# A change to a kernel

A Trainium2 kernel in raw Bass. Each change is traced through the code before it is run; then its result is given, and at the end why.

## The inputs

From the reference program:

~~~python
kernel_name = 'mk_adaln_d2_jaxref_r8_ca90e5'
~~~

The reference program's inputs, by name, type and shape:

~~~text
L0_attn_hidden_states: float32 [8, 256, 128]
L0_attn_Wq: float32 [128, 128]
L0_attn_bq: float32 [128]
L0_attn_Wv: float32 [128, 128]
L0_attn_bv: float32 [128]
L0_attn_anomaly_matrix: float32 [128, 128]
L0_ffn_router_w: float32 [128, 8]
L0_ffn_router_b: float32 [8]
L0_ffn_sw1: float32 [128, 256]
L0_ffn_sb1: float32 [256]
L0_ffn_sw2: float32 [256, 128]
L0_ffn_sb2: float32 [128]
L0_ffn_rw1: float32 [8, 128, 256]
L0_ffn_rb1: float32 [8, 256]
L0_ffn_rw2: float32 [8, 256, 128]
L0_ffn_rb2: float32 [8, 128]
L0_c: float32 [8, 128]
L0_wmod: float32 [128, 768]
L1_attn_Wq: float32 [128, 128]
L1_attn_bq: float32 [128]
L1_attn_Wk: float32 [128, 128]
L1_attn_bk: float32 [128]
L1_attn_Wv: float32 [128, 128]
L1_attn_bv: float32 [128]
L1_attn_temperature: float32 [16, 1, 1]
L1_ffn_gate_w: float32 [8, 128]
L1_ffn_w_gate: float32 [8, 128, 176]
L1_ffn_w_up: float32 [8, 128, 176]
L1_ffn_w_down: float32 [8, 176, 128]
L1_ffn_sw_gate: float32 [128, 176]
L1_ffn_sw_up: float32 [128, 176]
L1_ffn_sw_down: float32 [176, 128]
L1_ffn_shared_gate_w: float32 [1, 128]
L1_c: float32 [8, 128]
L1_wmod: float32 [128, 768]
~~~

## The kernel

This version passes the check below. Parts that the changes do not touch are left out, as marked.

~~~python
from contextlib import ExitStack
import concourse.bass as bass
from concourse import mybir
D = 128
B, S = 8, 256
TOK = B * S
NT = TOK // D
TPB = S // D
NP = B // 2
TPP = NT // NP
PT = TOK // NP
E = 8
# ... lines 13 to 18 left out
HEADS, DH = 16, 8
HPG = 4
NG = B * HEADS // HPG
GPB = HEADS // HPG
# ... lines 23 to 26 left out
STEPS0 = (E + 1) * C0
EPS = 1e-5
def two_block_adaln(nc, a, out, scratch):
    fp32, fp32r = mybir.dt.float32, mybir.dt.float32r
    bf16, u32 = mybir.dt.bfloat16, mybir.dt.uint32
    ACT, ALU, AX = mybir.ActivationFunctionType, mybir.AluOpType, mybir.AxisListType
    with ExitStack() as ctx:
        def sb(name, shape, dt=fp32):
            return ctx.enter_context(nc.sbuf_tensor(name, shape, dt))
        def sem(name):
            return ctx.enter_context(nc.semaphore(name))
        X = sb("X", [128, NT, D])
        SC = sb("SC", [128, NT, D])
        AO = SC
        XT = sb("XT", [128, TOK])
# ... lines 42 to 49 stand in the diff
            PR = sb_early("PR", [128, NT, S])
            PRT = sb_early("PRT", [128, B, TPB, S])
            tqT = sb_early("tqT", [128, TOK])
            V = sb_early("V", [128, NT, D])
            w0q = sb_early("w0q", [128, D]); w0v = sb_early("w0v", [128, D]); w0a = sb_early("w0a", [128, D])
            b0v = sb_early("b0v", [128, D])
            mrow0 = sb_early("mrow0", [128, B, D])
        EX = sb("EX", [128, 3, HPG, 2 * S])
        VS = sb("VS", [128, 2, GPP, S], fp32r)
        KS = sb("KS", [128, 2, GPP, S], fp32r)
        selstage = PRT[:, 2:B, :, :].rearrange("p b j q -> p (b j q)")[:, 0:E * D + FP]
        HH = tqT
        ident = sb("ident", [128, 128])
        identb = sb("identb", [128, 128], bf16)
# ... lines 64 to 77 stand in the diff
        b0q = sb("b0q", [128, 1])
        rw0 = sb("rw0", [128, E]); rb0 = sb("rb0", [128, E])
        ub0 = sb("ub0", [128, E + 1, C0]); sb2 = sb("sb2", [128, 1])
        db0 = tmp[0:3 * E, 2, 0:D]; dbr = tmp[0:3 * E, 2, D:2 * D]
        dbp = sb("dbp", [3 * E, 3, D], bf16)
# ... lines 83 to 86 left out
        WH = sb("WH", [128, 3 * FP], fp32r)
        WL = sb("WL", [128, 3 * FP], fp32r)
# ... lines 89 to 109 stand in the diff
        tif = sb("tif", [128, RP, 2]); tden = sb("tden", [128, RP]); trc = sb("trc", [128, RP])
        tw = sb("tw", [128, RP, 2]); oh = sb("oh", [128, RP, 2, E])
# ... lines 112 to 116 left out
        kvs = sb("kvs", [128, KVR, 4, D], fp32r)
        nm1 = sb("nm1", [128, 4, HPG, 2]); Z1 = sb("Z1", [128, 4, HPG, 2])
# ... lines 119 to 129 stand in the diff
                 "y_sb", "z_ps", "z_read", "g_ps", "u_ps", "gact_ready", "u_read",
                 "q1_ps", "q1_sb", "kv_ps",
                 "kvs_ready", "s1_ps", "nm1_ready", "e1_ready", "rz_ready", "qs_ready", "c1_ps",
                 "o1_ready", "gated", "x1_ready", "v_step", "pool_const"]
# ... lines 134 to 136 left out
        ld_x = [sem(f"ld_x{p}") for p in range(NP)]
        kv_out = [sem(f"kv_out{r}") for r in range(KVR)]
        kv_in = [sem(f"kv_in{p}") for p in range(NP)]
        ao_out = [sem(f"ao_out{b}") for b in range(B)]
        ao_in = [sem(f"ao_in{b}") for b in range(B)]
        stored = sem("stored")
        block = ctx.enter_context(nc.Block())
        def per_partition(v, n):
            return v.rearrange("(p n) -> p n", n=n)
        def tiles(p):
            return range(TPP * p, TPP * p + TPP)
        def half(p):
            return slice(TPP * (p % 2), TPP * (p % 2) + TPP)
        def summed(n):
# ... lines 151 to 171 stand in the diff
            load(rb0[:, :], a["L0_ffn_router_b"].partition_broadcast(128), "ld_b")
            load(ub0[:, :, :], a["ub0T"].rearrange("p (e c) -> p e c", c=C0), "ld_b")
            load(sb2[:, :], per_partition(a["L0_ffn_sb2"], 1), "ld_b")
            for n in range(3):
                load(db0[E * n:E * n + E, :], a["L0_ffn_rb2"], "ld_b")
            load(w0q[:, :], a["WqT0"], "ld_w0")
            load(w0v[:, :], a["WvT0"], "ld_w0")
            load(w0a[:, :], a["L0_attn_anomaly_matrix"], "ld_w0")
            load(b0q[:, :], per_partition(a["L0_attn_bq"], 1), "ld_w0")
            load(b0v[:, :], a["L0_attn_bv"].partition_broadcast(128), "ld_w0")
            load(rw0[:, :], a["L0_ffn_router_w"], "ld_w0")
            load(b1v[:, :], a["L1_attn_bv"].partition_broadcast(128), "ld_w0")
            ups = stage0[:, 0:STEPS0 * D].rearrange("p (e h) -> p e h", e=E + 1)
            downs = stage0[:, STEPS0 * D:].rearrange("p (e c d) -> p e c d", e=E + 1, c=C0)
            load(ups[:, 0:E, :], a["L0_ffn_rw1"].rearrange("e d h -> d e h"), "ld_f0")
# ... lines 187 to 218 left out
            def kv_load(p, stored_pairs):
                for r in range(KVR):
                    sp.wait_ge(kv_out[r], 16 * TPP * stored_pairs // KVR)
# ... lines 222 to 230 left out
            def attention_out(b):
                sp.wait_ge(s["o1_ready"], GPB * (b + 1))
                for j in range(HPG):
                    dst = scratch["ao"][b * S:(b + 1) * S, :].rearrange(
                        "(g j d h) c -> j d g (h c)", j=HPG, d=DH, h=2)[j]
                    sp.dma_start(dst, O[32 * j:32 * j + DH, b % 2, :, :]).then_inc(ao_out[b], 16)
# ... lines 237 to 256 left out
            attention_out(B - 2)
            attention_out(B - 1)
            for p in range(NP):
                sp.wait_ge(s["z_read"], NP + p + 1)
                sp.dma_start(out.rearrange("(t p) d -> p t d", p=128)[:, TPP * p:TPP * p + TPP, :],
                             X[:, TPP * p:TPP * p + TPP, :]).then_inc(stored, 16)
            sp.wait_ge(stored, 16 * NP)
        @block.gpsimd
        def _(pool):
            nc.gpsimd.memset(mhalf[:, :], -0.5).then_inc(s["pool_const"], 1)
            nc.gpsimd.memset(phalf[:, :], 0.5).then_inc(s["pool_const"], 1)
            nc.gpsimd.memset(ones[:, :], 1.0).then_inc(s["pool_const"], 1)
            pool.wait_ge(s["pool_const"], 3)
            def root(k, p):
                pool.wait_ge(s[f"ve_ready{k}"], p + 1)
# ... lines 272 to 291 stand in the diff
                nc.gpsimd.tensor_tensor(XL[:, p % 2, :], XT[:, cols(p)], XH[:, p % 2, :].bitcast(fp32), ALU.subtract
                                        ).then_inc(s["xl_ready"], 1)
            def low_part(u, source):
                pool.wait_ge(s["high_ready"], u + 1)
                if u >= 3:
                    pool.wait_ge(s["down_done"], u - 2)
# ... lines 298 to 304 stand in the diff
                if p + 1 < NP and i == 5:
                    low_input(0, p + 1)
                if p >= 1 and i == 8:
                    root(2, p - 1)
                if p + 2 < NP and i == 15:
                    root(1, p + 2)
            def clear(w):
                if w == 0:
                    pool.wait_ge(s["down_done"], summed(NP))
                    pool.wait_ge(s["low_ready"], NP * STEPS0)
# ... lines 315 to 340 left out
            def attention_residual(b):
# ... lines 342 to 347 left out
                nc.gpsimd.tensor_tensor(X[:, ts, :], X[:, ts, :], AO[:, ts, :], ALU.add).then_inc(s["x1_ready"], 1)
# ... lines 349 to 378 left out
        def _(dve):
            v = nc.vector
            step = [0]
            def link(ins):
                step[0] += 1
                ins.then_inc(s["v_step"], 1)
                dve.wait_ge(s["v_step"], step[0])
            def guard(dst, gate, tmp):
                v.tensor_scalar(tmp, gate, 0.0, 2.0, ALU.is_ge, ALU.mult)
                link(v.scalar_tensor_tensor(out=gate, in0=gate, scalar=-1.0, in1=gate, op0=ALU.mult, op1=ALU.max))
                link(v.tensor_scalar(gate, gate, 0.25, None, ALU.max))
                return v.scalar_tensor_tensor(out=dst, in0=tmp, scalar=-1.0, in1=gate,
                                              op0=ALU.add, op1=ALU.mult)
            def pair(p):
# ... lines 393 to 398 stand in the diff
                    last = v.bn_stats(st[:, t, :], X[:, t, :])
                link(last)
                for t in ts:
                    last = v.bn_aggr(mv[:, k, t, :], st[:, t, :])
                link(last)
                if half == 0:
                    return
                v.tensor_scalar(ve[:, k, pair(p)], mv[:, k, pair(p), 1], EPS, None, ALU.add
                                ).then_inc(s[f"ve_ready{k}"], 1)
            def ln_apply(k, p, half=None):
                dve.wait_ge(s[f"rstd_ready{k}"], p + 1)
                if k >= 1:
                    dve.wait_ge(s[f"xt_ps{k - 1}"], p + 1)
                for t in {None: tiles(p), 0: tiles(p)[0:2], 1: tiles(p)[2:4]}[half]:
                    last = v.tensor_scalar(SC[:, t, :], X[:, t, :], mv[:, k, t, 0:1],
                                           rstd[:, k, t:t + 1], ALU.subtract, ALU.mult)
                if half != 0:
                    last.then_inc(s[f"xn_ready{k}"], 1)
            def router_logits(l, p):
                n, n9, ts = NP * l + p, E + l, half(p)
                dve.wait_ge(s["r_ps"], n + 1)
                R = P[:, MISC, 0:TPP * n9].rearrange("p (t e) -> p t e", e=n9)
                if l == 0:
                    link(v.tensor_tensor(lg[:, ts, 0:E], R, rb0[:, :].unsqueeze(1).broadcast_to([128, TPP, E]), ALU.add))
                else:
                    link(v.tensor_copy(lg[:, ts, :], R))
                link(v.reduce_max(nmr[:, ts], lg[:, ts, 0:E], AX.X))
                if l == 1:
                    v.tensor_scalar(ld[:, ts, E], lg[:, ts, E], -1.0, None, ALU.mult)
                v.tensor_tensor(ld[:, ts, 0:E], lg[:, ts, 0:E],
                                nmr[:, ts].unsqueeze(2).broadcast_to([128, TPP, E]), ALU.subtract
                                ).then_inc(s["rd_ready"], 1)
            def router_weights(l, p, part):
# ... lines 432 to 462 left out
                if part == 3:
                    link(v.tensor_tensor(res[:, ts, 0:n9], W[:, ts, 0:n9], WP[:, ts, 0:n9], ALU.subtract))
                    link(v.tensor_copy(WP[:, ts, n9:2 * n9], res[:, ts, 0:n9]))
                    v.tensor_tensor(WP[:, ts, 2 * n9:3 * n9], res[:, ts, 0:n9], WP[:, ts, n9:2 * n9],
                                    ALU.subtract).then_inc(s["w_ready"], 1)
# ... lines 468 to 478 left out
            def add_experts(l, p):
                n = NP * l + p
                dve.wait_ge(s["z_ps"], n + 1)
                v.tensor_tensor(X[:, pair(p), :], X[:, pair(p), :],
                                P[:, MISC, :].rearrange("p (t d) -> p t d", d=D), ALU.add
                                ).then_inc(s["z_read"], 1)
                dve.wait_ge(s["z_read"], n + 1)
            def kv(*ts):
                for t in ts:
# ... lines 488 to 491 left out
                    ps = P[:, MISC, (t % 2) * 2 * D:(t % 2) * 2 * D + 2 * D]
                    v.tensor_tensor(kvf[:, t % 2, 0, :], ps[:, 0:D], b1v[:, :], ALU.add)
                    link(v.scalar_tensor_tensor(out=kvf[:, t % 2, 1, :], in0=ps[:, D:2 * D],
                                                scalar=temp[:, t % 2:t % 2 + 1], in1=b1kt[:, t % 2, :],
                                                op0=ALU.mult, op1=ALU.add))
                    link(v.tensor_copy(kvs[:, t % KVR, 0:4:2, :], kvf[:, t % 2, :, :]))
# ... lines 498 to 593 stand in the diff
                p, i = divmod(u, STEPS0)
                if i < E * C0:
# ... lines 596 to 599 left out
                    v.tensor_tensor(hidf[:, u % 2, :], act_out[:, u % 3, :], P[:, bank_bc(p * E + i // C0), :],
                                    ALU.mult).then_inc(s["bc_read"], 1)
                if p + 1 < NP:
                    if i == 7:
                        router_logits(0, p + 1)
# ... lines 605 to 610 left out
                if p >= 1:
# ... lines 612 to 619 left out
                    if i == 14 and p == 1:
                        dve.wait_ge(s["ld_w1"], 16 * N_LD["ld_w1"])
# ... lines 622 to 629 left out
            def maxima(g, h):
                bank = bank_s1(g, 2 * h)
                dve.wait_ge(s["s1_ps"], HPG * g + 2 * h + 2)
                v.tensor_reduce(nm1[:, g % 4, 2 * h:2 * h + 2, :],
                                P[:, bank:bank + 2, :].rearrange("p j (h s) -> p (j h) s", h=2),
                                AX.X, ALU.max, negate=True).then_inc(s["nm1_ready"], 1)
# ... lines 636 to 640 left out
            def outputs(g):
# ... lines 642 to 645 left out
                v.tensor_copy(O[:, b % 2, g % GPB, :], P[:, BANK_C1, 0:S]).then_inc(s["o1_ready"], 1)
# ... lines 647 to 681 left out
            for n in range(NP * C1):
# ... lines 683 to 691 left out
                v.tensor_tensor(hidf[:, n % 2, :], gu[:, n % 2, :], P[:, bank_bc(n), :],
                                ALU.mult).then_inc(s["bc_read"], 1)
                if p in (1, 2):
# ... lines 695 to 698 left out
                    if i in (1, 2):
                        ln_apply(3, p + 1, i - 1)
                if p in (0, 1) and i in (10, 11):
                    ln_stats(3, p + 2, i - 10)
# ... lines 703 to 708 left out
            add_experts(1, NP - 1)
        @block.scalar
# ... lines 711 to 719 stand in the diff
                    b = 2 * p + h
                    last = sc.activation(XT[:, b * S:(b + 1) * S], P[:, bank_xt0[p], h * S:(h + 1) * S],
                                         ACT.Identity, bias=mcol[:, 0, 0, b:b + 1], scale=mcol[:, 0, 1, b:b + 1])
                last.then_inc(s["hh_ready"], 1)
                act.wait_ge(s["hh_ready"], 2 * p + 1)
                sc.activation(HH[:, cols(p)], XT[:, cols(p)], ACT.Square).then_inc(s["hh_ready"], 1)
# ... lines 726 to 751 stand in the diff
                for h in range(2):
                    b = 2 * p + h
                    last = sc.activation(XT[:, b * S:(b + 1) * S], P[:, MISC, h * S:(h + 1) * S], ACT.Identity,
                                         bias=mcol[:, l, m, b:b + 1], scale=mcol[:, l, m + 1, b:b + 1])
                last.then_inc(s[f"xt_sb{k}"], 1)
            def high_input(l, p):
# ... lines 758 to 760 left out
                sc.activation(XH[:, p % 2, :], XT[:, cols(p)], ACT.Copy).then_inc(s["xh_ready"], 1)
            def router_exp(l, p):
                act.wait_ge(s["rd_ready"], NP * l + p + 1)
                sc.activation(ex[:, half(p), 0:E + l], ld[:, half(p), 0:E + l], ACT.Exp).then_inc(s["rex_ready"], 1)
# ... lines 765 to 769 left out
            def queries_out(p):
                act.wait_ge(s["q1_ps"], p + 1)
                sc.activation(qT[:, cols(p)], P[:, MISC, :], ACT.Identity, bias=b1q[:, :]).then_inc(s["q1_sb"], 1)
            def high_part(u, source):
                if u >= 3:
                    act.wait_ge(s["down_done"], u - 2)
                sc.activation(hidh[:, u % 3, :], source, ACT.Copy).then_inc(s["high_ready"], 1)
# ... lines 777 to 780 left out
            act.wait_ge(s["ld_b"], 16 * N_LD["ld_b"])
            act.wait_ge(s["ld_w1"], 16 * N_LD["ld_w1"])
# ... lines 783 to 790 left out
            for u in range(NP * STEPS0):
# ... lines 792 to 799 left out
                sc.activation(act_out[:, u % 3, :], P[:, bank_up(u), :], ACT.Gelu,
                              bias=ub0[:, i // C0, i % C0:i % C0 + 1]).then_inc(s["act_ready"], 1)
# ... lines 802 to 846 left out
            for n in range(NP * C1):
# ... lines 848 to 853 left out
                sc.activation(act_out[:, n % 3, :], P[:, bank_g(n), :], ACT.Silu).then_inc(s["gact_ready"], 1)
# ... lines 855 to 867 left out
        def _(pe):
            mm = nc.tensor.matmul
            reader = {}
            def claim(bank, who, value):
                if bank in reader:
                    pe.wait_ge(*reader[bank])
                reader[bank] = (s[who], value)
            def split_mm(bank, w, m, xh, xl, start, stop):
# ... lines 876 to 953 stand in the diff
                n, n9, k = NP * l + p, E + l, (1, 3)[l]
                pe.wait_ge(s[f"xt_sb{k}"], p + 1)
                claim(MISC, "rd_ready", n + 1)
                for i, t in enumerate(tiles(p)):
                    last = mm(P[:, MISC, i * n9:(i + 1) * n9], XT[:, t * D:(t + 1) * D],
                              (rw0, rw1)[l][:, :], start=True, stop=True)
                last.then_inc(s["r_ps"], 1)
            def weights_back(l, p):
                n, n9 = NP * l + p, E + l
                pe.wait_ge(s["w_ready"], n + 1)
                claim(MISC, "wt_sb", n + 1)
                for i, t in enumerate(tiles(p)):
                    last = nc.tensor.transpose(P[0:3 * n9, MISC, 0:PT // 2].bitcast(bf16)[:, i * D:(i + 1) * D],
                                               WP[:, TPP * (p % 2) + i, 0:3 * n9], identb[:, :])
                last.then_inc(s["wt_ps"], 1)
            def tokens_back(l, p):
                n = NP * l + p
                pe.wait_ge(s["y_sb"], n + 1)
                claim(MISC, "z_read", n + 1)
                for i in range(TPP):
                    last = nc.tensor.transpose(P[:, MISC, i * D:(i + 1) * D], yT[:, n % 2, i * D:(i + 1) * D],
                                               ident[:, :])
                last.then_inc(s["z_ps"], 1)
            def project_q(p):
                pe.wait_ge(s["xt_sb2"], p + 1)
                claim(MISC, "q1_sb", p + 1)
                mm(P[:, MISC, :], w1q[:, :], XT[:, cols(p)], start=True, stop=True).then_inc(s["q1_ps"], 1)
            def project_kv(n):
                claim(MISC, "kvs_ready", 2 * n + 2)
                for i in range(2):
                    t = 2 * n + i
# ... lines 985 to 996 stand in the diff
                if i == 0:
                    claim(bank_y0[p], "y_sb", p + 1)
                    for n in range(3):
                        mm(P[:, bank_y0[p], :], dbp[:, n, :], WPT[0:3 * E, p % 2, :], start=(n == 0), stop=False)
                pe.wait_ge(s["high_ready"], u + 1)
                pe.wait_ge(s["low_ready"], u + 1)
                last = split_mm(bank_y0[p], (STEPS0 + i) * D, D, hidh[:, u % 3, :], hidl[:, u % 3, :],
                                False, i == STEPS0 - 1)
                last.then_inc(s["down_done"], 1)
            for u in range(NP * STEPS0):
                p, i = divmod(u, STEPS0)
# ... lines 1008 to 1064 left out
            for g in range(NG):
# ... lines 1066 to 1078 left out
                if g == 9:
                    pe.wait_ge(s["ld_r1"], 16 * N_LD["ld_r1"])
# ... lines 1081 to 1104 left out
            for n in range(NP * C1):
# ... lines 1106 to 1119 left out
                if p in (1, 2):
                    if i == 4:
                        transpose_tokens(3, p + 1, MISC)
                    if i == 7:
                        route(1, p + 1)
# ... lines 1125 to 1129 left out
                down1(n)
            tokens_back(1, NP - 1)
# ... lines 1132 to 1143 stand in the diff
bank_y1 = 5
def bank_up(u):
# ... lines 1146 to 1151 stand in the diff
    return n % 2
def bank_u(n):
    return (2, 6)[n % 2]
_NAMED = ["L0_wmod", "L1_wmod", "L0_attn_anomaly_matrix", "L0_attn_bq", "L0_attn_bv",
# ... lines 1156 to 1159 left out
def kernel(**inputs):
# ... lines 1161 to 1178 left out
    put("sel0", np.tile(np.repeat(np.eye(E, dtype=np.float32), D, axis=1), (3, 1)))
    sel1 = np.tile(np.repeat(np.eye(E + 1, dtype=np.float32), H1, axis=1), (3, 1))
# ... lines 1181 to 1190 left out
~~~

## The check

Each version is built for the chip and then run in the instruction-level simulator with its race detector on. The run must end, and the outputs must be finite and agree with the reference within bounds. A version can fail by a data race, a semaphore race, a deadlock, NaN or inf, wrong values, a read of memory that it has not written, or a refusal by the build. The simulator fills memory that was never written with NaN and refuses most reads of bytes that still belong to an earlier tile. The race detector takes semaphore waits and drains, with what follows from them, as order. Queue order serves between TensorE's matmuls and transposes, except in the row-tile case below; on another engine it does not order a compute instruction's write after an earlier compute instruction's read, whatever the distance. It also counts as data races, when nothing orders them, two engines on one PSUM bank and 32-partition quadrant, reads included; two matmuls from different row tiles of one tiling mode into one bank and quadrant; and two Pool instructions in which different Q7 cores both read or both write the same 16 partitions, the cores being counted from each operand's start partition. A wait on an engine's compute instruction covers its earlier compute instructions. Most reads of SBUF or PSUM bytes last written under another tensor's name are refused, padding included.

## Change 1, to the kernel above

~~~diff
--- before.py
+++ after.py
@@ -42,8 +42,6 @@
         XH = sb("XH", [128, 2, PT], fp32r)
         XL = sb("XL", [128, 2, PT], fp32r)
         qT = sb("qT", [128, TOK])
-        with ExitStack() as first:
-            stage0 = first.enter_context(nc.sbuf_tensor("stage0", [128, 2 * STEPS0 * D], fp32))
         with ExitStack() as early:
             def sb_early(name, shape, dt=fp32):
                 return early.enter_context(nc.sbuf_tensor(name, shape, dt))
@@ -64,14 +62,16 @@
         ones = sb("ones", [128, 128])
         iota = sb("iota", [128, E])
         yT = sb("yT", [128, 2, PT])
-        O = sb("O", [128, 2, GPB, S])
         tmp = sb("tmp", [128, 4, PT])
         gu = tmp[:, 0:2, :]
         hidf = tmp[:, 2:4, :]
+        with ExitStack() as first:
+            stage0 = first.enter_context(nc.sbuf_tensor("stage0", [128, 2 * STEPS0 * D], fp32))
         with ExitStack() as between:
             EX3 = between.enter_context(nc.sbuf_tensor("EX3", [128, HPG, 2 * S], fp32))
         hidh = sb("hidh", [128, 3, PT], fp32r)
         hidl = sb("hidl", [128, 3, PT], fp32r)
+        O = sb("O", [128, 2, GPB, S])
         def ex1(g, j):
             return EX[:, g % 4, j, :] if g % 4 < 3 else EX3[:, j, :]
         stage1 = tmp[:, :, :].rearrange("p r n -> p (r n)")[:, 0:FP]
@@ -89,21 +89,19 @@
         wmod = sb("wmod", [128, 2, 6 * D])
         act_out = wmod[:, :, :].rearrange("p l n -> p (l n)").rearrange("p (r n) -> p r n", r=3)
         cT = sb("cT", [128, 2, B]); scT = sb("scT", [128, 2, B])
-        scB = O[:, :, :, :].rearrange("p r g n -> p (r g n)").rearrange("p (l b d) -> p l b d", l=2, b=B)
         sel0f = selstage[0:3 * E, 0:E * D]; sel0 = sb("sel0", [3 * E, E * D], bf16)
         sel1f = selstage[0:3 * (E + 1), E * D:]; sel1 = sb("sel1", [3 * (E + 1), FP], bf16)
         mrow1 = sb("mrow1", [128, B, D])
         mcol = sb("mcol", [128, 2, 6, B])
-        gtmp = tqT[:, :].rearrange("p (l b d) -> p l b d", l=2, b=B)
         gtmc = sb("gtmc", [128, 2, B])
         st = sb("st", [128, NT, 6]); mv = sb("mv", [128, 4, NT, 2])
         ve = sb("ve", [128, 4, NT]); rstd = sb("rstd", [128, 4, NT])
         mhalf = sb("mhalf", [128, NT]); phalf = sb("phalf", [128, NT])
-        dg = tmp[:, 0, :].rearrange("p (t d) -> p t d", d=D); ss = sb("ss", [128, NT]); nrm = sb("nrm", [128, NT])
+        dg = tmp[:, 0:4:3, :].rearrange("p r (t d) -> p r t d", d=D); ss = sb("ss", [128, NT]); nrm = sb("nrm", [128, NT])
         rn = sb("rn", [128, NT])
         nm0 = sb("nm0", [128, NT]); nms0 = sb("nms0", [128, NT]); Z0 = sb("Z0", [128, NT])
         nz = sb("nz", [128, NT])
-        ctmp = tmp[:, 1, 0:TPB * D].rearrange("p (t d) -> p t d", d=D)
+        ctmp = tmp[:, 1, :].rearrange("p (r t d) -> p r t d", r=2, d=D)
         RP = 2 * TPP
         lg = sb("lg", [128, RP, E + 1]); ld = sb("ld", [128, RP, E + 1]); ex = sb("ex", [128, RP, E + 1])
         nmr = sb("nmr", [128, RP]); top = sb("top", [128, RP, 8]); tix = sb("tix", [128, RP, 8], u32)
@@ -119,11 +117,11 @@
         rz1 = sb("rz1", [128, 4, HPG, 2])
         qs4 = sb("qs4", [128, 2, HPG, 2, HPG, DH])
         P = ctx.enter_context(nc.psum_tensor("P", [128, 8, PT], fp32))
-        names = ["ld_c", "ld_b", "ld_w0", "ld_f0", "ld_w1", "ld_r1", "silu_done", "identb_done",
-                 "scb_done", "const_done", "mod_ps", "mod_sb", "mod_done", "ss_ps", "ss_ready",
+        names = ["ld_c", "ld_b", "ld_w0", "ld_f0", "ld_w1", "ld_r1", "ld_m1", "silu_done", "identb_done",
+                 "const_done", "sel_done", "mod_ps", "mod_sb", "mod_done", "gates_ready", "gate_ps", "gate_sb", "ss_ps", "ss_ready",
                  "hh_ready", "nrm_ready", "dg_ready", "rn_ps",
                  "q0_ps", "q0_sb", "v0_ps", "v0_sb", "tq_ps", "tq_sb",
-                 "s0_ps", "nm0_ready", "p0_ready", "pt_ps", "pt_sb", "c0_ps", "c0_read",
+                 "s0_ps", "nm0_ready", "p0_ready", "pt_ps", "pt_sb", "c0_ps", "c0_read", "x0_ready",
                  "w0_high", "w0_low", "zeroed", "stage_loaded", "w1_high", "w1_low",
                  "xh_ready", "xl_ready", "r_ps", "rd_ready", "rex_ready", "w_ready", "wt_ps", "wt_sb",
                  "up_ps", "act_ready", "bc_ps", "bc_read", "high_ready", "low_ready", "down_done",
@@ -151,21 +149,22 @@
             return min(n, NP) * STEPS0 + max(n - NP, 0) * C1
         def cols(p):
             return slice(PT * p, PT * p + PT)
-        N_LD = {"ld_c": 5, "ld_b": 9, "ld_w0": 7, "ld_f0": 4, "ld_w1": 6, "ld_r1": 2}
+        N_LD = {"ld_c": 3, "ld_m1": 2, "ld_b": 9, "ld_w0": 7, "ld_f0": 4, "ld_w1": 6, "ld_r1": 2}
         @block.sync
         def _(sp):
             def load(dst, src, name):
                 sp.dma_start(dst, src).then_inc(s[name], 16)
-            load(cT[:, 0, :], a["c0T"], "ld_c")
-            load(wmod[:, 0, :], a["L0_wmod"], "ld_c")
             for p in range(NP):
                 sp.dma_start(X[:, TPP * p:TPP * p + TPP, :],
                              a["x"].rearrange("(t p) d -> p t d", p=128)[:, TPP * p:TPP * p + TPP, :]
                              ).then_inc(ld_x[p], 16)
                 if p == 0:
-                    load(cT[:, 1, :], a["c1T"], "ld_c")
+                    load(cT[:, 0, :], a["c0T"], "ld_c")
+                    load(wmod[:, 0, :], a["L0_wmod"], "ld_c")
                     load(ident[:, :], a["ident"], "ld_c")
-                    load(wmod[:, 1, :], a["L1_wmod"], "ld_c")
+                if p == 1:
+                    load(cT[:, 1, :], a["c1T"], "ld_m1")
+                    load(wmod[:, 1, :], a["L1_wmod"], "ld_m1")
             load(iota[:, :], a["iota"].partition_broadcast(128), "ld_b")
             load(sel0f[:, :], a["sel0"], "ld_b")
             load(sel1f[:, :], a["sel1"], "ld_b")
@@ -272,20 +271,36 @@
                 ts = slice(TPP * p, TPP * p + TPP)
                 nc.gpsimd.tensor_tensor(rstd[:, k, ts], ve[:, k, ts], mhalf[:, 0:TPP], ALU.pow
                                         ).then_inc(s[f"rstd_ready{k}"], 1)
-            for p in range(NP):
-                root(0, p)
-            for p in range(NP):
+            def norm(p):
                 pool.wait_ge(s["ss_ready"], p + 1)
                 ts = slice(TPP * p, TPP * p + TPP)
                 nc.gpsimd.tensor_tensor(nrm[:, ts], ss[:, ts], phalf[:, 0:TPP], ALU.pow
                                         ).then_inc(s["nrm_ready"], 1)
-            pool.wait_ge(s["ld_f0"], 16 * N_LD["ld_f0"])
-            for n in range(2 * STEPS0 // 4):
+            def add_attention0(b):
+                pool.wait_ge(s["c0_read"], b + 1)
+                ts = slice(TPB * b, TPB * b + TPB)
+                nc.gpsimd.tensor_tensor(X[:, ts, :], X[:, ts, :], ctmp[:, b % 2, :, :], ALU.add
+                                        ).then_inc(s["x0_ready"], 1)
+            def low_weights(n):
                 pool.wait_ge(s["w0_high"], n + 1)
                 c = slice(4 * D * n, 4 * D * n + 4 * D)
                 nc.gpsimd.tensor_tensor(WL[:, c], stage0[:, c], WH[:, c].bitcast(fp32), ALU.subtract
                                         ).then_inc(s["w0_low"], 1)
-            root(1, 0)
+            root(0, 0)
+            root(0, 1)
+            root(0, 2)
+            norm(0)
+            root(0, 3)
+            for p in range(1, NP):
+                norm(p)
+            for b in range(B):
+                low_weights(b)
+                add_attention0(b)
+                if b == 2:
+                    root(1, 0)
+                if b == 5:
+                    root(1, 1)
+            low_weights(B)
             def low_input(l, p):
                 n = NP * l + p
                 pool.wait_ge(s["xh_ready"], n + 1)
@@ -298,7 +313,6 @@
                 nc.gpsimd.tensor_tensor(hidl[:, u % 3, :], source, hidh[:, u % 3, :].bitcast(fp32), ALU.subtract
                                         ).then_inc(s["low_ready"], 1)
             low_input(0, 0)
-            root(1, 1)
             for u in range(NP * STEPS0):
                 p, i = divmod(u, STEPS0)
                 low_part(u, act_out[:, u % 3, :] if i >= E * C0 else hidf[:, u % 2, :])
@@ -393,6 +407,8 @@
                 return slice(TPP * p, TPP * p + TPP)
             def ln_stats(k, p, half=None):
                 ts = {None: tiles(p), 0: tiles(p)[0:2], 1: tiles(p)[2:4]}[half]
+                if k == 1:
+                    dve.wait_ge(s["x0_ready"], 2 * p + (1 if half == 0 else 2))
                 if k == 3:
                     dve.wait_ge(s["x1_ready"], 2 * p + (1 if half == 0 else 2))
                 for t in ts:
@@ -498,96 +514,108 @@
                     v.tensor_tensor(kvs[:, t % KVR, 1:4:2, :], kvf[:, t % 2, :, :],
                                     kvs[:, t % KVR, 0:4:2, :].bitcast(fp32), ALU.subtract
                                     ).then_inc(s["kvs_ready"], 1)
-            for p in range(NP):
-                dve.wait_ge(ld_x[p], 16)
-                if p == 1:
-                    dve.wait_ge(s["silu_done"], 1)
-                    for l in range(2):
-                        last = v.tensor_copy(scB[:, l, :, :], scT[:, l, :].unsqueeze(2).broadcast_to([128, B, D]))
-                    last.then_inc(s["scb_done"], 1)
-                ln_stats(0, p)
-            for p in range(NP):
-                ln_apply(0, p)
-            dve.wait_ge(s["mod_ps"], 1)
-            link(v.tensor_copy(mcol[:, :, :, :], P[:, 0, 0:12 * B].rearrange("p (l m b) -> p l m b", l=2, m=6)))
-            v.tensor_copy(mcol[:, :, 0, 0:1], mcol[:, :, 0, 0:1]).then_inc(s["mod_sb"], 1)
-            for m in (1, 4):
-                last = v.tensor_scalar(mcol[:, :, m, :], mcol[:, :, m, :], 1.0, None, ALU.add)
-            last.then_inc(s["mod_done"], 1)
-            for h in range(4):
-                dve.wait_ge(s["mod_ps"], h + 2)
-                v.tensor_copy((mrow0, mrow1)[h // 2][:, 4 * (h % 2):4 * (h % 2) + 4, :],
-                              P[:, h, :].rearrange("p (b d) -> p b d", d=D)).then_inc(s["mod_sb"], 1)
-            dve.wait_ge(s["ld_b"], 16 * N_LD["ld_b"])
-            v.tensor_copy(sel0[:, :], sel0f)
-            v.tensor_copy(sel1[:, :], sel1f)
-            link(v.tensor_copy(dbp[:, 0, :], db0[:, :]))
-            link(v.tensor_tensor(dbr[:, :], db0[:, :], dbp[:, 0, :], ALU.subtract))
-            link(v.tensor_copy(dbp[:, 1, :], dbr[:, :]))
-            v.tensor_tensor(dbp[:, 2, :], dbr[:, :], dbp[:, 1, :], ALU.subtract).then_inc(s["const_done"], 1)
+            def modulation(l):
+                dve.wait_ge(s["mod_ps"], l + 1)
+                v.tensor_copy(mcol[:, l, :, :], P[:, bank_mod[l], 0:6 * B].rearrange("p (m b) -> p m b", m=6)
+                              ).then_inc(s["mod_sb"], 1)
+                dve.wait_ge(s["mod_sb"], l + 1)
+                for m in (1, 4):
+                    last = v.tensor_scalar(mcol[:, l, m, :], mcol[:, l, m, :], 1.0, None, ALU.add)
+                last.then_inc(s["mod_done"], 1)
+                guard(mcol[:, l, 2:6:3, :], mcol[:, l, 2:6:3, :], gtmc[:, :, :]).then_inc(s["gates_ready"], 1)
+                dve.wait_ge(s["gates_ready"], l + 1)
+            def squares_sum(p):
+                dve.wait_ge(s["ss_ps"], p + 1)
+                v.tensor_copy(ss[:, pair(p)], P[:, bank_ss[p], 0:TPP]).then_inc(s["ss_ready"], 1)
             def norms(p):
                 dve.wait_ge(s["nrm_ready"], p + 1)
                 link(v.tensor_scalar(rn[:, pair(p)], nrm[:, pair(p)], 1e-9, None, ALU.add))
                 link(v.reciprocal(rn[:, pair(p)], rn[:, pair(p)]))
-                if p >= 1:
-                    dve.wait_ge(s["rn_ps"], p)
-                for i, t in enumerate(tiles(p)):
-                    last = v.tensor_scalar(dg[:, i, :], ident[:, :], rn[:, t:t + 1], None, ALU.mult)
-                last.then_inc(s["dg_ready"], 1)
-            for p in range(NP):
-                dve.wait_ge(s["ss_ps"], p + 1)
-                v.tensor_copy(ss[:, pair(p)], P[:, bank_ss[p], 0:TPP]).then_inc(s["ss_ready"], 1)
-                if p >= 1:
-                    norms(p - 1)
-            norms(NP - 1)
-            for p in range(NP):
+                if p >= 2:
+                    dve.wait_ge(s["rn_ps"], p - 1)
+                v.tensor_tensor(dg[:, p % 2, :, :], ident[:, :].unsqueeze(1).broadcast_to([128, TPP, D]),
+                                rn[:, pair(p)].unsqueeze(2).broadcast_to([128, TPP, D]), ALU.mult
+                                ).then_inc(s["dg_ready"], 1)
+            def unit_input(p):
                 dve.wait_ge(s["rn_ps"], p + 1)
                 v.tensor_tensor(XT[:, cols(p)], XT[:, cols(p)], P[:, bank_rn[p], :], ALU.mult
                                 ).then_inc(s["xt_sb0"], 1)
-            dve.wait_ge(s["mod_sb"], 5)
-            for l, rows in enumerate((mrow0, mrow1)):
-                rows = rows[:, :, :].rearrange("p b d -> p (b d)")
-                link(guard(rows, rows, gtmp[:, l, :, :].rearrange("p b d -> p (b d)")))
-            link(guard(mcol[:, :, 5, :], mcol[:, :, 5, :], gtmc[:, :, :]))
-            dve.wait_ge(s["ld_w0"], 16 * N_LD["ld_w0"])
-            for p in range(NP):
+            def values(p):
                 dve.wait_ge(s["v0_ps"], p + 1)
                 v.tensor_tensor(V[:, pair(p), :],
                                 P[:, bank_v0[p], :].rearrange("p (t d) -> p t d", d=D),
                                 b0v[:, :].unsqueeze(1).broadcast_to([128, TPP, D]), ALU.add).then_inc(s["v0_sb"], 1)
-            for p in range(NP):
-                dve.wait_ge(s["tq_ps"], p + 1)
-                v.tensor_copy(tqT[:, cols(p)], P[:, bank_tq[p], :]).then_inc(s["tq_sb"], 1)
-            for b in range(B):
+            def maxima0(b):
                 dve.wait_ge(s["s0_ps"], b + 1)
                 ts = slice(TPB * b, TPB * b + TPB)
-                link(v.reduce_max(nm0[:, ts], P[:, bank_s0[b], :].rearrange("p (i t) -> p i t", i=TPB), AX.X))
+                link(v.reduce_max(nm0[:, ts], P[:, bank_s0(b), :].rearrange("p (i t) -> p i t", i=TPB), AX.X))
                 v.tensor_scalar(nms0[:, ts], nm0[:, ts], -(D ** -0.5), None, ALU.mult).then_inc(s["nm0_ready"], 1)
             def context0(b):
                 dve.wait_ge(s["c0_ps"], b + 1)
                 ts = slice(TPB * b, TPB * b + TPB)
                 link(v.reciprocal(nz[:, ts], Z0[:, ts]))
                 link(v.tensor_tensor(nz[:, ts], nz[:, ts], nrm[:, ts], ALU.mult))
+                dve.wait_ge(s["gate_sb"], 2)
+                if b >= 2:
+                    dve.wait_ge(s["x0_ready"], b - 1)
                 for i in range(TPB):
                     t = TPB * b + i
-                    last = v.scalar_tensor_tensor(out=ctmp[:, i, :], in0=P[:, bank_c0[b], i * D:(i + 1) * D],
+                    last = v.scalar_tensor_tensor(out=ctmp[:, b % 2, i, :], in0=P[:, bank_c0(b), i * D:(i + 1) * D],
                                                   scalar=nz[:, t:t + 1], in1=mrow0[:, b, :],
                                                   op0=ALU.mult, op1=ALU.mult)
-                link(last)
-                v.tensor_tensor(X[:, ts, :], X[:, ts, :], ctmp[:, :, :], ALU.add).then_inc(s["c0_read"], 1)
-                dve.wait_ge(s["c0_read"], b + 1)
-            context0(0)
-            context0(1)
-            ln_stats(1, 0)
-            context0(2)
-            ln_apply(1, 0)
-            context0(3)
-            context0(4)
-            ln_stats(1, 1)
-            context0(5)
-            router_logits(0, 0)
-            context0(6)
-            context0(7)
+                last.then_inc(s["c0_read"], 1)
+            def statistics0(p):
+                dve.wait_ge(ld_x[p], 16)
+                ln_stats(0, p)
+            statistics0(0)
+            ln_apply(0, 0)
+            statistics0(1)
+            modulation(0)
+            ln_apply(0, 1)
+            statistics0(2)
+            squares_sum(0)
+            ln_apply(0, 2)
+            norms(0)
+            modulation(1)
+            statistics0(3)
+            squares_sum(1)
+            ln_apply(0, 3)
+            unit_input(0)
+            norms(1)
+            squares_sum(2)
+            dve.wait_ge(s["ld_w0"], 16 * N_LD["ld_w0"])
+            values(0)
+            unit_input(1)
+            squares_sum(3)
+            norms(2)
+            for b in range(B + 3):
+                if b < B:
+                    maxima0(b)
+                if b == 0:
+                    values(1)
+                if b == 1:
+                    unit_input(2)
+                    norms(3)
+                if b == 2:
+                    unit_input(3)
+                if b in (3, 4):
+                    values(b - 1)
+                if b >= 3:
+                    context0(b - 3)
+                if b == 5:
+                    ln_stats(1, 0)
+                if b == 6:
+                    ln_apply(1, 0)
+                if b == 7:
+                    dve.wait_ge(s["ld_b"], 16 * N_LD["ld_b"])
+                    link(v.tensor_copy(dbp[:, 0, :], db0[:, :]))
+                    link(v.tensor_tensor(dbr[:, :], db0[:, :], dbp[:, 0, :], ALU.subtract))
+                    link(v.tensor_copy(dbp[:, 1, :], dbr[:, :]))
+                    v.tensor_tensor(dbp[:, 2, :], dbr[:, :], dbp[:, 1, :], ALU.subtract).then_inc(s["const_done"], 1)
+                if b == 8:
+                    ln_stats(1, 1)
+                if b == 9:
+                    router_logits(0, 0)
             for part in range(4):
                 router_weights(0, 0, part)
             for u in range(NP * STEPS0):
@@ -711,9 +739,11 @@
         def _(act):
             sc = nc.scalar
             act.wait_ge(s["ld_c"], 16 * N_LD["ld_c"])
-            sc.activation(scT[:, :, :], cT[:, :, :], ACT.Silu).then_inc(s["silu_done"], 1)
+            sc.activation(scT[:, 0, :], cT[:, 0, :], ACT.Silu).then_inc(s["silu_done"], 1)
+            act.wait_ge(s["ld_m1"], 16 * N_LD["ld_m1"])
+            sc.activation(scT[:, 1, :], cT[:, 1, :], ACT.Silu).then_inc(s["silu_done"], 1)
             sc.activation(identb[:, :], ident[:, :], ACT.Copy).then_inc(s["identb_done"], 1)
-            for p in range(NP):
+            def modulate0(p):
                 act.wait_ge(s["xt_ps0"], p + 1)
                 act.wait_ge(s["mod_done"], 1)
                 for h in range(2):
@@ -726,26 +756,57 @@
             def high_weights(n):
                 c = slice(4 * D * n, 4 * D * n + 4 * D)
                 sc.activation(WH[:, c], stage0[:, c], ACT.Copy).then_inc(s["w0_high"], 1)
-            act.wait_ge(s["ld_f0"], 16 * N_LD["ld_f0"])
-            for n in range(2 * STEPS0 // 4):
-                high_weights(n)
-            act.wait_ge(s["ld_w0"], 16 * N_LD["ld_w0"])
-            for p in range(NP):
+            def queries0(p):
                 act.wait_ge(s["q0_ps"], p + 1)
                 sc.activation(qT[:, cols(p)], P[:, bank_q0[p], :], ACT.Identity, bias=b0q[:, :]).then_inc(s["q0_sb"], 1)
-            act.wait_ge(s["const_done"], 1)
-            act.wait_ge(s["w0_low"], 2 * STEPS0 // 4)
-            for b in range(B):
-                act.wait_ge(s["nm0_ready"], b + 1)
-                for i in range(TPB):
-                    t = TPB * b + i
-                    sc.activation(PR[:, t, :], P[:, bank_s0[b], i * S:(i + 1) * S], ACT.Exp,
-                                  bias=nms0[:, t:t + 1], scale=D ** -0.5,
-                                  accum_out=Z0[:, t:t + 1]).then_inc(s["p0_ready"], 1)
-            for b in range(B):
-                act.wait_ge(s["pt_ps"], b + 1)
-                sc.activation(PRT[:, b, :, :], P[:, bank_pt[b], :].rearrange("p (j q) -> p j q", j=TPB),
-                              ACT.Copy).then_inc(s["pt_sb"], 1)
+            def anomaly_queries(p):
+                act.wait_ge(s["tq_ps"], p + 1)
+                sc.activation(tqT[:, cols(p)], P[:, bank_tq[p], :], ACT.Copy).then_inc(s["tq_sb"], 1)
+            def gate_rows(h):
+                act.wait_ge(s["gate_ps"], h + 1)
+                sc.activation((mrow0, mrow1)[h // 2][:, 4 * (h % 2):4 * (h % 2) + 4, :],
+                              P[:, bank_gate[h], :].rearrange("p (b d) -> p b d", d=D), ACT.Copy
+                              ).then_inc(s["gate_sb"], 1)
+            for p in range(NP):
+                modulate0(p)
+            act.wait_ge(s["ld_w0"], 16 * N_LD["ld_w0"])
+            queries0(0)
+            anomaly_queries(0)
+            queries0(1)
+            for b in range(B + 3):
+                if b == 1:
+                    anomaly_queries(1)
+                if b < B:
+                    act.wait_ge(s["nm0_ready"], b + 1)
+                    for i in range(TPB):
+                        t = TPB * b + i
+                        sc.activation(PR[:, t, :], P[:, bank_s0(b), i * S:(i + 1) * S], ACT.Exp,
+                                      bias=nms0[:, t:t + 1], scale=D ** -0.5,
+                                      accum_out=Z0[:, t:t + 1]).then_inc(s["p0_ready"], 1)
+                if b in (1, 3):
+                    queries0(2 + b // 2)
+                if b in (2, 6):
+                    gate_rows(b // 2 - 1)
+                    gate_rows(b // 2)
+                if b in (2, 4):
+                    anomaly_queries(1 + b // 2)
+                if b == 0:
+                    act.wait_ge(s["ld_b"], 16 * N_LD["ld_b"])
+                    sc.activation(sel0[:, :], sel0f, ACT.Copy).then_inc(s["sel_done"], 1)
+                if b == 3:
+                    sc.activation(sel1[:, :], sel1f, ACT.Copy).then_inc(s["sel_done"], 1)
+                if b == 4:
+                    act.wait_ge(s["sel_done"], 2)
+                if b == 0:
+                    act.wait_ge(s["ld_f0"], 16 * N_LD["ld_f0"])
+                if b < B:
+                    high_weights(b)
+                if b == B:
+                    high_weights(B)
+                if 2 <= b < B + 2:
+                    act.wait_ge(s["pt_ps"], b - 1)
+                    sc.activation(PRT[:, b - 2, :, :], P[:, bank_pt(b - 2), :].rearrange("p (j q) -> p j q", j=TPB),
+                                  ACT.Copy).then_inc(s["pt_sb"], 1)
             def modulate(k, p):
                 l, m = ((0, 3), (1, 0), (1, 3))[k - 1]
                 act.wait_ge(s[f"xt_ps{k}"], p + 1)
@@ -876,78 +937,79 @@
                 mm(P[:, bank, :], WH[:, w:w + m], xh, start=start, stop=False)
                 mm(P[:, bank, :], WL[:, w:w + m], xh, start=False, stop=False)
                 return mm(P[:, bank, :], WH[:, w:w + m], xl, start=False, stop=stop)
-            pe.wait_ge(s["silu_done"], 1)
-            claim(0, "mod_sb", 1)
-            for l in range(2):
+            def modulation(l):
+                pe.wait_ge(s["silu_done"], l + 1)
+                claim(bank_mod[l], "mod_sb", l + 1)
                 for m in range(6):
-                    last = mm(P[:, 0, (l * 6 + m) * B:(l * 6 + m + 1) * B], wmod[:, l, m * D:(m + 1) * D],
+                    last = mm(P[:, bank_mod[l], m * B:(m + 1) * B], wmod[:, l, m * D:(m + 1) * D],
                               scT[:, l, :], start=True, stop=True)
-            last.then_inc(s["mod_ps"], 1)
+                last.then_inc(s["mod_ps"], 1)
             def transpose_tokens(k, p, bank):
                 pe.wait_ge(s[f"xn_ready{k}"], p + 1)
                 claim(bank, f"xt_sb{k}", p + 1)
                 for i, t in enumerate(tiles(p)):
                     last = nc.tensor.transpose(P[:, bank, i * D:(i + 1) * D], SC[:, t, :], ident[:, :])
                 last.then_inc(s[f"xt_ps{k}"], 1)
-            for p in range(NP):
+            def transpose0(p):
                 transpose_tokens(0, p, bank_xt0[p])
                 reader[bank_xt0[p]] = (s["hh_ready"], 2 * p + 1)
-            pe.wait_ge(s["scb_done"], 1)
-            for h in range(4):
-                claim(h, "mod_sb", h + 2)
+            def gate_rows(h):
+                pe.wait_ge(s["gates_ready"], h // 2 + 1)
+                claim(bank_gate[h], "gate_sb", h + 1)
                 for i in range(4):
-                    last = mm(P[:, h, i * D:(i + 1) * D], scB[:, h // 2, 4 * (h % 2) + i, :],
-                              wmod[:, h // 2, 2 * D:3 * D], start=True, stop=True)
-                last.then_inc(s["mod_ps"], 1)
-            pe.wait_ge(s["pool_const"], 3)
-            for p in range(NP):
+                    last = mm(P[:, bank_gate[h], i * D:(i + 1) * D],
+                              mcol[:, h // 2, 2, 4 * (h % 2) + i:4 * (h % 2) + i + 1].broadcast_to([128, 128]),
+                              ident[:, :], start=True, stop=True)
+                last.then_inc(s["gate_ps"], 1)
+            def squares_sum(p):
+                pe.wait_ge(s["pool_const"], 3)
                 pe.wait_ge(s["hh_ready"], 2 * p + 2)
                 claim(bank_ss[p], "ss_ready", p + 1)
                 for i, t in enumerate(tiles(p)):
                     last = mm(P[:, bank_ss[p], i:i + 1], HH[:, t * D:(t + 1) * D], ones[:, 0:1], start=True, stop=True)
                 last.then_inc(s["ss_ps"], 1)
-            for p in range(NP):
+            def norms(p):
                 pe.wait_ge(s["dg_ready"], p + 1)
                 claim(bank_rn[p], "xt_sb0", p + 1)
-                mm(P[:, bank_rn[p], :], ones[:, :], dg[:, :, :].rearrange("p t d -> p (t d)"), start=True, stop=True
-                   ).then_inc(s["rn_ps"], 1)
-            pe.wait_ge(s["ld_w0"], 16 * N_LD["ld_w0"])
-            for p in range(NP):
+                mm(P[:, bank_rn[p], :], ones[:, :], dg[:, p % 2, :, :].rearrange("p t d -> p (t d)"),
+                   start=True, stop=True).then_inc(s["rn_ps"], 1)
+            def project_q0(p):
                 pe.wait_ge(s["xt_sb0"], p + 1)
                 claim(bank_q0[p], "q0_sb", p + 1)
                 mm(P[:, bank_q0[p], :], w0q[:, :], XT[:, cols(p)], start=True, stop=True).then_inc(s["q0_ps"], 1)
+            def project_v0(p):
                 claim(bank_v0[p], "v0_sb", p + 1)
                 for i, t in enumerate(tiles(p)):
                     last = mm(P[:, bank_v0[p], i * D:(i + 1) * D], XT[:, t * D:(t + 1) * D], w0v[:, :],
                               start=True, stop=True)
                 last.then_inc(s["v0_ps"], 1)
-            for p in range(NP):
+            def anomaly_queries(p):
                 pe.wait_ge(s["q0_sb"], p + 1)
                 claim(bank_tq[p], "tq_sb", p + 1)
                 mm(P[:, bank_tq[p], :], w0a[:, :], qT[:, cols(p)], start=True, stop=True).then_inc(s["tq_ps"], 1)
-            for b in range(B):
+            def scores0(b):
                 pe.wait_ge(s["tq_sb"], b // 2 + 1)
-                claim(bank_s0[b], "p0_ready", TPB * (b + 1))
+                claim(bank_s0(b), "p0_ready", TPB * (b + 1))
                 for i in range(TPB):
                     t = TPB * b + i
-                    last = mm(P[:, bank_s0[b], i * S:(i + 1) * S], qT[:, t * D:(t + 1) * D],
+                    last = mm(P[:, bank_s0(b), i * S:(i + 1) * S], qT[:, t * D:(t + 1) * D],
                               tqT[:, b * S:(b + 1) * S], start=True, stop=True)
                 last.then_inc(s["s0_ps"], 1)
-            for b in range(B):
+            def transpose_numerators(b):
                 pe.wait_ge(s["p0_ready"], TPB * (b + 1))
-                claim(bank_pt[b], "pt_sb", b + 1)
+                claim(bank_pt(b), "pt_sb", b + 1)
                 for j in range(TPB):
                     for i in range(TPB):
-                        last = nc.tensor.transpose(P[:, bank_pt[b], j * S + i * D:j * S + (i + 1) * D],
+                        last = nc.tensor.transpose(P[:, bank_pt(b), j * S + i * D:j * S + (i + 1) * D],
                                                    PR[:, TPB * b + i, j * D:(j + 1) * D], ident[:, :])
                 last.then_inc(s["pt_ps"], 1)
-            for b in range(B):
+            def context0(b):
                 pe.wait_ge(s["pt_sb"], b + 1)
                 pe.wait_ge(s["v0_sb"], b // 2 + 1)
-                claim(bank_c0[b], "c0_read", b + 1)
+                claim(bank_c0(b), "c0_read", b + 1)
                 for i in range(TPB):
                     for j in range(TPB):
-                        last = mm(P[:, bank_c0[b], i * D:(i + 1) * D], PRT[:, b, j, i * D:(i + 1) * D],
+                        last = mm(P[:, bank_c0(b), i * D:(i + 1) * D], PRT[:, b, j, i * D:(i + 1) * D],
                                   V[:, TPB * b + j, :], start=(j == 0), stop=(j == TPB - 1))
                 last.then_inc(s["c0_ps"], 1)
             def route(l, p):
@@ -985,12 +1047,57 @@
                     last = mm(P[:, MISC, i * 2 * D:(i + 1) * 2 * D], XT[:, t * D:(t + 1) * D],
                               w1vk[:, :], start=True, stop=True)
                 last.then_inc(s["kv_ps"], 1)
-            transpose_tokens(1, 0, MISC)
-            route(0, 0)
+            modulation(0)
+            transpose0(0)
+            transpose0(1)
+            squares_sum(0)
+            modulation(1)
+            transpose0(2)
+            norms(0)
+            squares_sum(1)
+            transpose0(3)
+            pe.wait_ge(s["ld_w0"], 16 * N_LD["ld_w0"])
+            project_q0(0)
+            squares_sum(2)
+            project_v0(0)
+            norms(1)
+            anomaly_queries(0)
+            squares_sum(3)
+            project_q0(1)
+            project_v0(1)
+            for b in range(B + 3):
+                if b < B:
+                    scores0(b)
+                if b == 0:
+                    anomaly_queries(1)
+                    norms(2)
+                if b == 1:
+                    project_q0(2)
+                    norms(3)
+                if b in (2, 6):
+                    gate_rows(b // 2 - 1)
+                    gate_rows(b // 2)
+                if b == 2:
+                    project_v0(2)
+                if b == 3:
+                    project_q0(3)
+                if 2 <= b < B + 2:
+                    transpose_numerators(b - 2)
+                if b in (2, 4):
+                    anomaly_queries(1 + b // 2)
+                if b == 3:
+                    project_v0(3)
+                if b >= 3:
+                    context0(b - 3)
+                if b == 7:
+                    transpose_tokens(1, 0, MISC)
+                if b == 9:
+                    route(0, 0)
             pe.wait_ge(s["identb_done"], 1)
             weights_back(0, 0)
             pe.wait_ge(s["w0_low"], 2 * STEPS0 // 4)
             pe.wait_ge(s["const_done"], 1)
+            pe.wait_ge(s["sel_done"], 2)
             pe.wait_ge(s["ld_w1"], 16 * N_LD["ld_w1"])
             def down0(u):
                 p, i = divmod(u, STEPS0)
@@ -1132,12 +1239,11 @@
 bank_xt0 = [4, 5, 6, 7]
 bank_ss = [0, 1, 2, 3]
 bank_rn = [4, 5, 6, 7]
-bank_q0 = [0, 1, 2, 3]
-bank_v0 = [4, 5, 6, 7]
-bank_tq = [0, 1, 2, 3]
-bank_s0 = [4, 5, 6, 7, 0, 1, 2, 3]
-bank_pt = [4, 5, 6, 7, 0, 1, 2, 3]
-bank_c0 = [7, 0, 1, 2, 3, 4, 5, 6]
+bank_q0 = [0, 1, 6, 7]
+bank_v0 = [2, 3, 7, 6]
+bank_tq = [4, 5, 6, 7]
+bank_mod = [0, 1]
+bank_gate = [6, 7, 6, 7]
 MISC = 7
 BANK_C1 = 6
 bank_y0 = [5, 6, 5, 6]
@@ -1146,6 +1252,12 @@
     return u % 3
 def bank_bc(m):
     return 3 + m % 2
+def bank_s0(b):
+    return b % 2
+def bank_pt(b):
+    return 2 + b % 2
+def bank_c0(b):
+    return 4 + b % 2
 def bank_s1(g, j):
     return 2 * ((2 * g + j // 2) % 3) + j % 2
 def bank_g(n):
~~~

### Trace

1. Diff by hunk.
- SBUF: `stage0` moves to after `tmp`; `O` moves to after `hidl`.
- Views: `scB` and `gtmp` go; `dg` becomes `tmp` rows 0 and 3; `ctmp` becomes two halves of row 1.
- Semaphores: `ld_m1`, `sel_done`, `gates_ready`, `gate_ps`, `gate_sb`, `x0_ready` arrive; `scb_done` goes.
- SP: loads reordered, `ld_c` 3, `ld_m1` 2.
- Pool: `norm`, `add_attention0`, `low_weights` interleaved.
- DVE: `ln_stats` waits on `x0_ready`; prologue becomes a software pipeline.
- ACT: split Silu, `tqT` copies, gate rows, sel copies, pipelined loop.
- PE: same pipeline; gates from `mcol` and `ident`; route moved before the last context.
- Bank maps changed.

2. Space. `STEPS0` is 18 (`i` reaches `E*C0`=16 with C0=2), so `stage0` is 2·18·128·4 = 18432 B. From its base Y: EX3 is Y..+8192; after it is released, `hidh` is 0..6144, `hidl` 6144..12288, `O` 12288..20480. These outlast `stage0`, so the new placement adds nothing to the final total. EX3 still misses `O`.

3. Does `hidh` or `hidl` overwrite `stage0` too early? ACT's `high_part(0)` follows an expert product, which needs PE results issued after `pe.wait_ge(s["w0_low"], 9)`. That covers Pool's nine `low_weights` reads and, through `w0_high`, ACT's reads. `O` is written in layer 1. PR no longer overlaps `stage0`, so removing ACT's old `w0_low` wait is harmless.

4. Loads. `ld_c` gets cT0, wmod0, ident: 3. `ld_m1` gets cT1, wmod1: 2. PE `modulation(1)` waits `silu_done` 2, which ACT posts after `ld_m1`. DVE reads `ident` only after `mod_ps`, which descends from `ld_c`. Each has its full count.

5. Gates. `mcol[:, l, 2:6:3, :]` is rows 2 and 5, shape [128,2,8], matching `gtmc`. PE's stationary operand is one `mcol` column repeated 128 times and the moving operand is identity: out[m,n] = mcol[n], the gate row on every partition. `gates_ready` h//2+1 covers h=0..3 as 1,1,2,2. The second `guard` reuses `gtmc` after the first was awaited. `mod_sb` is waited before the +1 update. Values agree with guarding the row.

6. `guard` overwrites `gate` just after reading it into `tmp`. Is that newly unordered? The function is unchanged and an `mcol` call already existed; the in-place pair is on one strict-FIFO DVE queue, but the printed check does not credit queue order there. The accepted version ran exactly this pair on `mcol` row 5, so this is a residual doubt, not a new ordering.

7. `tmp` rows. `norms(p)` for p=2 waits `rn_ps` 1, releasing row 0; p=3 waits 2, releasing row 3. `db0` and `dbr` stay in row 2. The first `hidf` write to row 2 depends on PE work after `const_done`, so the `dbr` read is over. `ctmp` at b=2 waits `x0_ready` 1 and at b=7 waits 6, exactly the add that used that half.

8. `tqT` aliases `HH`. ACT writes `tqT` cols(0) after `tq_ps` 1; PE issued `squares_sum(0)` earlier. For p=3, `squares_sum(3)` is before the loop. The Trainium skill (TensorE) says matmuls complete in program order, so `tq_ps` covers those reads.

9. Selection staging lies in PRT from b=2. ACT copies `sel0` at iteration 0 and `sel1` at 3; PRT[2] is first written at iteration 4, after `sel_done` 2. PE waits `sel_done` 2 before broadcasts. Closed.

10. Banks before the loop. Bank 0: mod (`mod_sb` 1), ss (`ss_ready` 1), q0. Bank 1 the same with 2. Bank 2: ss, then v0 waiting `ss_ready` 3, which DVE posts before `values(0)`. Bank 4: xt0, rn, tq. DVE reaches `squares_sum(1)` only after `modulation(1)`, matching PE. No cycle.

11. Banks in the loop. b=1: q0(2) on bank 6 waits `xt_sb0` 3, posted by DVE at b=1. b=2: gates on 6 (`q0_sb` 3) and 7 (`xt_sb0` 4, DVE b=2); v0(2) on 7 waits `gate_sb` 2; tq(2) on 6 waits `gate_sb` 1. b=3: q0(3) on 7 waits `v0_sb` 3, posted by DVE right after `maxima0(3)`; v0(3) on 6 waits `tq_sb` 3 from ACT b=2. b=4: tq(3) on 7 waits `q0_sb` 4 from ACT b=3. b=6: gates on 6 (`v0_sb` 4), 7 (`tq_sb` 4). Score banks 0/1 await both Exps, themselves after DVE's maximum. Context banks 4/5 first await `tq_sb` 1 and 2, then `c0_read`. ACT and DVE never share one bank unordered.

12. Pool cycle? At DVE b=5, `context0(2)` posts `c0_read` 3, then `ln_stats(1,0)` waits `x0_ready` 2: adds 0 and 1 need only `w0_high` 2. Pool's `root(1,0)` then follows. At b=8, `ln_stats(1,1)` waits 4, while Pool reaches add 5 before `root(1,1)`. `context0(7)` waits 6, available before that root. `low_weights(8)` has its ninth `w0_high` at ACT b=8. No loop.

13. X ordering. Pool's add follows `c0_read`, covering DVE's earlier X reads and `ld_x`. DVE statistics for p wait 2p+2, or 2p+1 for the first half. Later DVE updates of a pair follow that pair's statistics. Closed.

14. Tail. `transpose_tokens(1,0,7)` at PE b=7 waits `gate_sb` 4 and `xn_ready1`, from DVE b=6. `route(0,0)` at b=9 waits `xt_sb1`, posted by ACT after its loop; ACT's last need, `pt_ps` 8, is issued earlier in that same PE iteration. ACT waits `ld_w1` after posting `xt_sb1`. The SP lines that issue `ld_w1` are left out.

15. Weighing. The riskiest new access is reuse of bytes below `stage0` by `hidh`/`hidl`, closed by PE's `w0_low` wait of 9. Bank handovers and counts close through the last trip. The unseen `ld_w1` gate and the `guard` pair remain as doubts, neither shown to fail. Forecast: it passes.

Verdict before the run: it passes the check (chance of passing: 80 in 100).

### Result

The version passed the check.

## Why change 1 passed

A near version deadlocked:

~~~text
DeadlockException: Deadlock detected!
simulate(): machine quiescent with 50 timeline(s) still parked — deadlock:
  core 0 I-1174: parked on SemWait { wait: SyncWait { sync_type: semaphore, id: 129, ant_name: Some("s0_ps"), wait_mode: sem_ge_imm, wait_value: Some(4), wait_reg: None }, receive_overhead_ns: 7 }
  core 0 I-2982: parked on SemWait { wait: SyncWait { sync_type: semaphore, id: 127, ant_name: Some("tq_ps"), wait_mode: sem_ge_imm, wait_value: Some(3), wait_reg: None }, receive_overhead_ns: 8 }
[cut]
~~~

From that version to this one:

~~~diff
--- before.py
+++ after.py
@@ -786,4 +786,7 @@
                 if b in (1, 3):
                     queries0(2 + b // 2)
+                if b in (2, 6):
+                    gate_rows(b // 2 - 1)
+                    gate_rows(b // 2)
                 if b in (2, 4):
                     anomaly_queries(1 + b // 2)
@@ -793,7 +796,4 @@
                 if b == 3:
                     sc.activation(sel1[:, :], sel1f, ACT.Copy).then_inc(s["sel_done"], 1)
-                if b in (2, 6):
-                    gate_rows(b // 2 - 1)
-                    gate_rows(b // 2)
                 if b == 4:
                     act.wait_ge(s["sel_done"], 2)
~~~

The easiest place to break is ACT at `b == 2`. PE's order there includes `gate_rows(0)`, `gate_rows(1)`, `project_v0(2)`, `transpose_numerators(0)`, `anomaly_queries(2)`. `bank_gate` puts row group 1 on bank 7 and `bank_v0[2]` is also 7, so `claim(bank_v0[p], "v0_sb", p + 1)` first waits for `gate_sb` 2. Only ACT's `gate_rows(1)` posts that.

In this version ACT calls both `gate_rows` before `anomaly_queries(1 + b // 2)`. Thus `gate_sb` reaches 2, PE goes on to `tq_ps` 3, and ACT's next wait is met.

The near version put `gate_rows` after `anomaly_queries(2)`. ACT then waited for `tq_ps` 3, while PE, in front of that matmul, waited for `gate_sb` 2. The message shows I-2982 parked on `tq_ps` 3. I-1174, parked on `s0_ps` 4, is DVE's `maxima0(3)`, starved because `scores0(3)` comes in PE's next iteration. PE's own parked wait is in the cut part, so that end is likely, read from the code.

The rule comes from the code: each engine meets its waits in program order, so ACT must post what PE needs before ACT waits on later PE work. Other handovers pass the same test, such as `v0_sb` 3 posted after `maxima0(3)`.

On a chip. No chip run of this version is shown, and a pass in the simulator leaves that open.

The trace in hindsight. Step 11 decided most of it: its bank walk gives "v0(2) on 7 waits `gate_sb` 2", the wait that the near version could not meet. It did not compare ACT's order at `b == 2`, where `gate_rows` precedes `anomaly_queries`, so the real risk is closed only in part. Step 12 checks Pool's and DVE's order properly.

Step 2 takes C0 as 2 from a line left out; nine weight blocks agree with it. Step 14 leaves the `ld_w1` issue on unprinted SP lines, and the pass settles that no cycle forms there in the simulator. Step 6's `guard` doubt is settled for this checker only.

To carry over. When per-pair loops are merged into one software pipeline with shared PSUM banks, compare, for each iteration, the order in which the consumer engine posts bank releases with the order in which PE claims those banks. Before it has posted the release, a consumer must not wait for a matmul that PE issues behind a claim only that consumer can release.
